# A change to a kernel

A Trainium2 kernel in raw Bass. Each change is traced through the code before it is run; then its result is given, and at the end why.

## The inputs

The reference program's inputs, by name, type and shape:

~~~text
L0_attn_a_x: float32 [4, 512, 256]
L0_attn_a_Wq: float32 [256, 1280]
L0_attn_a_Wdkv: float32 [256, 64]
L0_attn_a_Wkr: float32 [256, 64]
L0_attn_a_Wukv: float32 [64, 512]
L0_attn_a_Wo: float32 [256, 256]
L0_attn_b_residual: float32 [2, 256, 256]
L0_attn_b_W_in: float32 [256, 1344]
L0_attn_b_conv_w: float32 [768, 4]
L0_attn_b_conv_b: float32 [768]
L0_attn_b_A_log: float32 [64]
L0_attn_b_D: float32 [64]
L0_attn_b_dt_bias: float32 [64]
L0_attn_b_norm_w: float32 [512]
L0_attn_b_W_out: float32 [512, 256]
L0_attn_b_mup_vector: float32 [1344]
L0_ffn_W1: float32 [8, 256, 512]
L0_ffn_b1: float32 [8, 512]
L0_ffn_W2: float32 [8, 512, 512]
L0_ffn_b2: float32 [8, 512]
L0_ffn_W3: float32 [8, 512, 256]
L0_ffn_b3: float32 [8, 256]
L0_ffn_Wg: float32 [256, 8]
L0_ffn_bg: float32 [8]
~~~

## The kernel

This version passes the check below. Parts that the changes do not touch are left out, as marked.

~~~python
from contextlib import ExitStack
import numpy as np
import concourse.bass as bass
from concourse import mybir
F32 = mybir.dt.float32
F16 = mybir.dt.float16
BF16 = mybir.dt.bfloat16
I32 = mybir.dt.int32
ALU = mybir.AluOpType
ACT = mybir.ActivationFunctionType
AX = mybir.AxisListType
ds = bass.ds
P = 128
B, S, D = 4, 512, 256
NT = B * S // P
TB = S // P
KD = D // P
EPS = 1e-5
NH, DH, DR, LAT = 16, 16, 64, 64
# ... lines 20 to 33 left out
    def sb(self, name, shape, dt=F32):
        return self.ctx.enter_context(self.nc.sbuf_tensor(f"{self.stage}_{name}", shape, dt))
# ... lines 36 to 44 left out
    def sem(self, name):
        self.sems.append(self.ctx.enter_context(self.nc.semaphore(f"{self.stage}_{name}")))
        return self.sems[-1]
# ... lines 48 to 60 left out
def wait_alone(eng, sem, value, passed):
    eng.wait_ge(sem, value)
    eng.sem_inc(passed, 1)
class Chain:
    def __init__(self, eng, sem, passed=None):
        self.eng, self.sem, self.passed, self.base, self.n = eng, sem, passed, 0, 0
    def __call__(self, ins):
# ... lines 68 to 71 left out
        else:
            wait_alone(self.eng, self.sem, self.base + self.n, self.passed)
# ... lines 74 to 80 left out
class SplitWeights:
# ... lines 82 to 91 left out
    def scalar(self, act, g):
        for i in self.split_at(g):
            act.wait_ge(self.loaded[i], 16)
            act.activation(whole(self.parts[i][1]), whole(self.staged[i]), ACT.Copy).then_inc(self.high_ready, 1)
# ... lines 96 to 102 left out
def layer_norm_stage(nc, stage, X, XN, XTh, XTl, identf, make_alongside=None):
    G = NT // TB
    with ExitStack() as ctx:
# ... lines 106 to 113 left out
        bank = t.banks()
# ... lines 115 to 122 left out
        def _(dve):
            link = Chain(dve, ordered)
            for g in range(G + 1):
                if g < G:
# ... lines 127 to 132 left out
                    dve.tensor_scalar(mv[:, :, 1], mv[:, :, 1], EPS, None, ALU.add).then_inc(var_ready, 1)
# ... lines 134 to 150 left out
        def _(act):
            for g in range(G + 1):
# ... lines 153 to 155 left out
                if g:
                    for k in range(KD):
                        act.wait_ge(xpose_ready, (g - 1) * KD + k + 1)
                        act.activation(XTh[:, k, tok(g - 1)], bank[(g - 1) % 2 * KD + k][:, :], ACT.Copy).then_inc(high_ready, 1)
# ... lines 160 to 179 left out
def constants_stage(nc, x, cos, sin, X, identf, identb, upper_neg, cosT, sinT):
    with ExitStack() as ctx:
# ... lines 182 to 185 left out
        def _(sp):
            sp.dma_start(X[:, :, :], x.rearrange("b (t p) d -> p (b t) d", p=P)).then_inc(loaded, 16)
            sp.dma_start(cosT[:, :], cos).then_inc(loaded, 16)
            sp.dma_start(sinT[:, :], sin).then_inc(loaded, 16)
            sp.wait_ge(loaded, 48)
        @block.gpsimd
        def _(pool):
            pool.memset(identf[:, :], 0.0).then_inc(cleared, 1)
            pool.memset(upper_neg[:, :], 0.0).then_inc(cleared, 1)
            pool.wait_ge(cleared, 2)
            pool.affine_select(out=identf[:, :], in_=identf[:, :], compare_op=ALU.not_equal, fill=1.0, base=0,
                               pattern=[[-1, P]], channel_multiplier=1).then_inc(made, 1)
            pool.affine_select(out=upper_neg[:, :], in_=upper_neg[:, :], compare_op=ALU.is_ge, fill=-1e30, base=0,
                               pattern=[[-1, P]], channel_multiplier=1).then_inc(made, 1)
            pool.wait_ge(made, 2)
# ... lines 201 to 207 stand in the diff
    with ExitStack() as ctx:
        t = Tensors(nc, ctx, "att")
# ... lines 210 to 215 stand in the diff
        v = t.sb("v", [P, 2, TB, NH, 2, DH + 1], F16)
        vh, vl = v[:, :, :, :, 0, :], v[:, :, :, :, 1, :]
        both = t.sb("both", [P, TB, DH])
        prob = t.sb("prob", [P, 2, 10 * P])
        pth, ptl = t.sb("pth", [P, 2, 10 * P], F16), t.sb("ptl", [P, 2, 10 * P], F16)
        nmax = t.sb("nmax", [P, 2, TB])
        rinv = t.sb("rinv", [P, TB])
        O = t.sb("O", [P, 2, TB, D])
        oTh, oTl = t.sb("oTh", [P, KD, S], F16), t.sb("oTl", [P, KD, S], F16)
        zeros = t.sb("zeros", [1, D])
        piece, halves = t.sb("piece", [P, 2, PIECE]), t.sb("halves", [P, 2, 2, PIECE], F16)
        bank = t.banks()
        sem = t.sem
        first_ready, second_ready = sem("first_ready"), sem("second_ready")
# ... lines 230 to 235 stand in the diff
        out_ready, inverted, out_copied = sem("out_ready"), sem("inverted"), sem("out_copied")
        passed, zeros_made, rows_cleared, ones_made = sem("passed"), sem("zeros_made"), sem("rows_cleared"), sem("ones_made")
        piece_in, piece_out = [[sem(f"piece_{what}{i}") for i in range(2)] for what in ("in", "out")]
        nope_out, nope_in = {n: sem(f"{n}_out") for n in ("qn", "kn")}, [sem(f"nope_in{i}") for i in range(2)]
        piece_high, piece_low = sem("piece_high"), sem("piece_low")
# ... lines 241 to 244 left out
        START = [("qn", 0), ("lat", 0), ("kn", 0), ("kr", 0), ("pair", 0), ("pair", 1), ("v", 0)]
        def job_at(g):
            b, h = divmod(g, NH)
            if h % 2 == 0:
                pr = g // 2 + 2
                return ("pair", pr) if pr < NPR else None
            name = {1: "oT", 3: "op", 5: "lat", 7: "qn", 9: "kn", 11: "kr", 13: "v"}.get(h)
            n = b - 1 if h < 5 else b + 1
# ... lines 253 to 259 stand in the diff
            if job in nth_second:
                eng.wait_ge(second_drained, nth_second[job] + 1)
        def moved_by(pr):
            return 16 * 4 * (pr // 2 + 1)
        HALF_IN = 16 * 7
        @block.sync
        def _(sp):
            sp.wait_ge(zeros_made, 1)
            sp.dma_start(xn_rows[0:1, :], zeros[:, :]).then_inc(rows_cleared, 16)
            def load(n):
                e, q = divmod(n, PIECES)
                sp.dma_start(piece[:, n % 2, :], ffn_w[e, q, :, :]).then_inc(piece_in[n % 2], 16)
# ... lines 272 to 276 left out
            def put_nope(job):
# ... lines 278 to 281 left out
                for x, part in enumerate((qnh, qnl) if what == "qn" else (knh, knl)):
                    sp.dma_start(nope[what == "kn", x, :, :].rearrange("(t p) n -> p t n", p=P), part[:, :, :]).then_inc(nope_out[what], 16)
            def get_nope(job, half):
                what, b = job
                heads = slice(half * NH // 2, (half + 1) * NH // 2)
                if b:
                    sp.wait_ge(score_ready, 3 * (b * NH - NH // 2 * (1 - half)))
                sp.wait_ge(nope_out[what], 32 * (b + 1))
                for r, x in enumerate((0, 0, 1) if what == "qn" else (0, 1, 0)):
                    rows = slice(DR + r * DH, DR + (r + 1) * DH)
                    to = Q[rows, heads, 1, :] if what == "qn" else KB[rows, heads, :]
                    sp.dma_start(to, nope[what == "kn", x, half * P:(half + 1) * P, :].rearrange("(h d) n -> d h n", d=DH)
                                 ).then_inc(nope_in[half], 16)
            def get_keys(b, half):
# ... lines 296 to 301 stand in the diff
                    sp.wait_ge(score_ready, 3 * (2 * pr + 2 - NH))
                sp.wait_ge(rope_high, turn["pair", pr] + 1)
                for x in range(2):
                    rows = slice(x * DR, (x + 1) * DR)
                    sp.dma_start(Q[0:DR, 2 * p + x, :, :], pair[rows, pr % 2, 0, :].unsqueeze(1).broadcast_to([DR, 2, S])
                                 ).then_inc(moved[pr % 2], 16)
                sp.wait_ge(rope_low, turn["pair", pr] + 1)
                for x in range(2):
                    rows = slice(x * DR, (x + 1) * DR)
                    sp.dma_start(Q[DR:2 * DR, 2 * p + x, 0, :], pair[rows, pr % 2, 1, :]).then_inc(moved[pr % 2], 16)
# ... lines 312 to 319 stand in the diff
            assemble(1)
            for g in range(NG):
# ... lines 322 to 327 stand in the diff
                    get_nope(("kn", b), 1)
                    get_keys(b, 1)
                if b + 1 < B:
                    if h == 9:
                        put_nope(("qn", b + 1))
# ... lines 333 to 347 left out
        def _(pe):
            def project(out, wh, wl, at, width, b):
                tok = slice(b * S, (b + 1) * S)
                for k in range(KD):
                    ins = product3(pe, out, (wh[:, k, at:at + width], wl[:, k, at:at + width]), (XTh[:, k, tok], XTl[:, k, tok]),
                                   k == 0, k == KD - 1)
                return ins
# ... lines 355 to 370 left out
            def keys(x):
                return product3(pe, bank[x][:, :], (wuh[:, x * P:(x + 1) * P], wul[:, x * P:(x + 1) * P]),
                                (ckh[:, :], ckl[:, :]), True, True)
            def wait_inputs(job):
                what, n = job
                if what in ("kn", "v"):
                    wait_drained(pe, ("lat", n))
                if what == "oT":
                    pe.wait_ge(out_copied, (n + 1) * NH)
                if what == "op":
                    wait_drained(pe, ("oT", n))
            def first_half(job):
                if job is None:
                    return
                what, n = job
# ... lines 386 to 391 stand in the diff
                    ins = project(bank[0][:, :], wxh, wxl, KR_AT, P, n)
                elif what == "lat":
                    ins = project(bank[0][0:LAT, :], wxh, wxl, LAT_AT, LAT, n)
                elif what == "qn":
                    ins = project(bank[0][:, :], wxh, wxl, QN_AT, P, n)
                elif what == "kn":
                    ins = keys(0)
                elif what == "v":
                    ins = values(0)
                elif what == "oT":
                    ins = turn_output(n, 0)
                else:
# ... lines 404 to 418 stand in the diff
                elif what == "kn":
                    ins = keys(1)
                elif what == "v":
                    ins = values(1)
                elif what == "oT":
# ... lines 424 to 427 left out
            def scores(g, u):
                b, h = divmod(g, NH)
                if u == 0 and g % 2 == 0:
                    pe.wait_ge(moved[g // 2 % 2], moved_by(g // 2))
                    pe.wait_ge(rope_high, turn["kr", b] + 1)
                    pe.wait_ge(nope_in[h // (NH // 2)], HALF_IN * (b + 1))
# ... lines 434 to 494 left out
        def _(act):
# ... lines 496 to 501 left out
                                         bias=nmax[:, g % 2, i:i + 1])
                ins.then_inc(prob_ready, 1)
            def high_probs(g, c):
                at, n = chunks[c]
                act.wait_ge(pT_ready, 3 * g + c + 1)
# ... lines 507 to 512 stand in the diff
                    act.wait_ge(first_ready, nth[job] + 1)
                else:
                    act.wait_ge(second_ready, nth_second[job] + 1)
                if what in ("qn", "kn") and n:
                    act.wait_ge(nope_out[what], 32 * n)
                if what == "lat":
                    act.activation(ckh[:, :], bank[0][0:LAT, :], ACT.Copy).then_inc(lat_high, 1)
                elif what == "qn":
                    act.activation(qnh[:, x, :], bank[x][:, :], ACT.Copy).then_inc(qn_high, 1)
                elif what == "kn":
                    act.activation(knh[:, x, :], bank[x][:, :], ACT.Copy, scale=ATT_SCALE).then_inc(kn_high, 1)
                elif what == "v":
                    act.activation(vh[:, n % 2, 2 * x:2 * x + 2, :, 0:DH],
                                   bank[x][:, :].rearrange("p (i h d) -> p i h d", i=2, d=DH), ACT.Copy).then_inc(v_high, 1)
                else:
                    act.activation(oTh[:, x, :], bank[x][:, :], ACT.Copy).then_inc(oT_high, 1)
            def high_rope(job):
# ... lines 530 to 533 left out
                act.wait_ge(summed, r + 1)
# ... lines 535 to 566 left out
        def _(dve):
            dve.memset(zeros[:, :], 0.0).then_inc(zeros_made, 1)
            dve.memset(vh[:, :, :, :, DH:DH + 1], 1.0).then_inc(ones_made, 1)
            dve.memset(vl[:, :, :, :, DH:DH + 1], 0.0).then_inc(ones_made, 1)
# ... lines 571 to 582 left out
            def outputs(g):
                at = g % 2 * 2 * P
                return bank[7][:, at:at + TB * 2 * (DH + 1)].rearrange("p (i x d) -> p i x d", x=2, d=DH + 1)
            def invert_sums(g):
                dve.wait_ge(out_ready, g + 1)
                dve.reciprocal(rinv[:, :].unsqueeze(2), outputs(g)[:, :, 0, DH:DH + 1]).then_inc(inverted, 1)
                dve.tensor_copy(both[:, :, :], outputs(g)[:, :, 1, 0:DH]).then_inc(inverted, 1)
                dve.wait_ge(inverted, 3 * g + 2)
                dve.tensor_tensor(both[:, :, :], outputs(g)[:, :, 0, 0:DH], both[:, :, :], ALU.add).then_inc(inverted, 1)
            def normalise(g):
                b, h = divmod(g, NH)
                dve.wait_ge(inverted, 3 * g + 3)
                dve.tensor_tensor(O[:, b % 2, :, h * DH:(h + 1) * DH], both[:, :, :],
# ... lines 596 to 602 stand in the diff
                        dve.wait_ge(first_ready, nth[job] + 1)
                    else:
                        dve.wait_ge(second_ready, nth_second[job] + 1)
                if what in ("pair", "kr"):
                    r, table = turn[job], sinT if x else cosT
                    if r >= 2:
                        dve.wait_ge(summed, r - 1)
                    to = turned[:, r % 2, x, :]
                    if what == "kr":
                        ins = dve.scalar_tensor_tensor(to, bank[x][:, :], ATT_SCALE, table[:, :], ALU.mult, ALU.mult)
                    else:
                        ins = dve.tensor_tensor(to, bank[x][:, :], table[:, :], ALU.mult)
                elif what == "op":
                    xt = X[:, n * TB + 2 * x:n * TB + 2 * x + 2, :].rearrange("p i d -> p (i d)")
                    ins = dve.tensor_tensor(xt, bank[x][:, :], xt, ALU.add)
                elif what == "lat":
                    dve.wait_ge(lat_high, n + 1)
                    ins = dve.tensor_tensor(ckl[:, :], bank[0][0:LAT, :], ckh[:, :], ALU.subtract)
                elif what == "qn":
                    dve.wait_ge(qn_high, 2 * n + x + 1)
                    ins = dve.tensor_tensor(qnl[:, x, :], bank[x][:, :], qnh[:, x, :], ALU.subtract)
                elif what == "kn":
# ... lines 625 to 627 left out
                elif what == "v":
                    dve.wait_ge(v_high, 2 * n + x + 1)
                    tiles = slice(2 * x, 2 * x + 2)
                    ins = dve.tensor_tensor(vl[:, n % 2, tiles, :, 0:DH], bank[x][:, :].rearrange("p (i h d) -> p i h d", i=2, d=DH),
# ... lines 632 to 635 left out
                ins.then_inc(second_drained if x else first_drained, 1)
# ... lines 637 to 664 left out
                    drain(job, x)
        @block.gpsimd
        def _(pool):
            def sum_rope(job):
                what, n = job
# ... lines 670 to 679 stand in the diff
                if what not in ("pair", "kr"):
                    return
                r = turn[job]
                wait_alone(pool, rope_high, r + 1, passed)
                if what == "kr":
                    if n:
                        for half in range(2):
                            wait_alone(pool, nope_in[half], HALF_IN * n, passed)
                    ins = pool.tensor_tensor(krl[:, :], rope[0:DR, r % 2, :], KA[0:DR, n % 2, :], ALU.subtract)
                else:
                    ins = pool.tensor_tensor(pair[:, n % 2, 1, :], rope[:, r % 2, :], pair[:, n % 2, 0, :], ALU.subtract)
                ins.then_inc(rope_low, 1)
            def high_piece(n):
                wait_alone(pool, piece_in[n % 2], 16 * (n // 2 + 1), passed)
                if n >= 2:
                    wait_alone(pool, piece_out[n % 2], 16 * (n // 2), passed)
                pool.tensor_copy(halves[:, n % 2, 0, :], piece[:, n % 2, :]).then_inc(piece_high, 1)
            def low_piece(n):
                wait_alone(pool, piece_high, n + 1, passed)
# ... lines 699 to 711 left out
def ffn_stage(nc, stage, ins, X, split_w, xn_rows, y_rows, row_moves, c, out):
    G, C = NT // TB, NSLOT * ST // P
    PAIR = TOPK * NT
    identf = c["identf"]
    with ExitStack() as ctx:
        t = Tensors(nc, ctx, stage)
        sb, sem = t.sb, t.sem
# ... lines 719 to 730 left out
        XTh, XTl = (t.at(n, [P, 2, KD, S], F16, second + i * 2 * KD * S * 2) for i, n in enumerate(("XTh", "XTl")))
# ... lines 732 to 739 left out
        tile_start, before, ones = sb("tile_start", [P, NSLOT]), sb("before", [P, P], BF16), sb("ones", [P, P], BF16)
# ... lines 741 to 743 left out
        mask, both = sb("mask", two), sb("both", grid, BF16)
# ... lines 745 to 756 left out
        bank = t.banks()
        loaded, biases = sem("loaded"), sem("biases")
        weights = [sem(f"weights{e}") for e in range(NE)]
# ... lines 760 to 788 left out
        def _(sp):
            sp.dma_start(wg[:, :, :], ins["L0_ffn_Wg"].rearrange("(k p) n -> p k n", p=P)).then_inc(loaded, 16)
            sp.dma_start(bg[:, :], ins["L0_ffn_bg"].unsqueeze(0).broadcast_to([P, NE])).then_inc(loaded, 16)
            def expert(e):
                sp.dma_start(W[:, e * 2 * WCOLS:(e + 1) * 2 * WCOLS], split_w[e, :, :]).then_inc(weights[e], 16)
# ... lines 794 to 801 left out
            sp.dma_start(b3b[:, :, :], ins["L0_ffn_b3"].unsqueeze(0).broadcast_to([P, NE, D])).then_inc(biases, 16)
# ... lines 803 to 807 left out
            for e in range(NE):
                sp.wait_ge(weights[e], 16)
# ... lines 810 to 864 left out
        def _(pe):
            def turn(g):
# ... lines 867 to 931 left out
            def layer3(j):
# ... lines 933 to 935 left out
                for a in range(2):
                    for k in range(KH):
                        rows = slice(a * P, (a + 1) * P)
# ... lines 939 to 954 left out
        def _(act):
# ... lines 956 to 960 left out
            def copy_turned(g):
                if g >= 2:
                    act.wait_ge(logits_ready, g - 1)
                for k in range(KD):
                    act.wait_ge(xpose_ready, g * KD + k + 1)
                    act.activation(XTh[:, g % 2, k, :], bank[g % 2 * KD + k][:, :], ACT.Copy).then_inc(xt_high, 1)
            act.wait_ge(loaded, 32)
            act.activation(wgh[:, :, :], wg[:, :, :], ACT.Copy).then_inc(wg_high, 1)
# ... lines 969 to 988 left out
            def high_in(j):
                act.wait_ge(xT_ready, j + 1)
                act.activation(xTh[:, :, :].rearrange("p k n -> p (k n)"), bank[0][:, :], ACT.Copy).then_inc(xT_high, 1)
# ... lines 992 to 1003 left out
            if out is not None:
                for g in range(G):
                    act.wait_ge(added, (g + 1) * TOPK * TB)
                    act.dma_start(group_rows(out.rearrange("b s d -> (b s) d"), g),
                                  X[:, g * TB:(g + 1) * TB, :]).then_inc(stored, 16)
                act.wait_ge(stored, 16 * G)
        @block.vector
        def _(dve):
            link = Chain(dve, ordered)
            def statistics(g):
# ... lines 1014 to 1020 left out
                dve.tensor_scalar(mv[:, tiles_of, 1], mv[:, tiles_of, 1], EPS, None, ALU.add).then_inc(var_ready, 1)
# ... lines 1022 to 1066 left out
            dve.tensor_tensor(both[:, :, :], mask[:, 0, :, :], mask[:, 1, :, :], ALU.add).then_inc(both_ready, 1)
# ... lines 1068 to 1106 left out
            dve.tensor_tensor(to_rows[:, :], second_f[:, :], place_f[:, :], ALU.add).then_inc(to_ready, 1)
# ... lines 1108 to 1127 left out
            def finish(j, par):
# ... lines 1129 to 1131 left out
                dve.tensor_tensor(y[:, par, :, :], bank[5][:, :].rearrange("p (a d) -> p a d", a=2),
                                  b3b[:, ds(e, 1), :].broadcast_to([P, 2, D]), ALU.add).then_inc(y_ready, 1)
# ... lines 1134 to 1146 left out
            for g in range(G):
                for k in range(TOPK):
# ... lines 1149 to 1152 left out
                    for n in range(TB):
                        dve.scalar_tensor_tensor(X[:, g * TB + n, :], back[:, i % 4, n, :], gate[:, k, g * TB + n:g * TB + n + 1],
                                                 X[:, g * TB + n, :], ALU.mult, ALU.add).then_inc(added, 1)
SH, SP_, SS, SK = 64, 8, 128, 4
CH = 64
SD = SH * SP_
CONV = SD + 2 * SS
CB = CONV // P
PROJ = SD + CONV + SH
XB = SD // P
LOG_TERMS = 8
UNSCALE = 2.0 ** -14
class SsmWeights:
    def __init__(self, t, ins, scratch, wih, wil, conv_w, conv_b, dt_bias, neg_a, d_col):
        self.ins, self.wih, self.wil, self.conv_w, self.conv_b = ins, wih, wil, conv_w, conv_b
# ... lines 1168 to 1173 left out
    def sync(self, sp):
        ins, loaded = self.ins, self.loaded
# ... lines 1176 to 1178 left out
        for half in range(2):
            rows = slice(half * SH, (half + 1) * SH)
            sp.dma_start(self.a_log[rows, :], col("A_log")).then_inc(loaded, 16)
            sp.dma_start(self.dt_bias[rows, :], col("dt_bias")).then_inc(loaded, 16)
# ... lines 1183 to 1198 left out
    def scalar(self, act, g):
        if g == 3:
            act.wait_ge(self.scaled, 1)
            act.activation(self.wih[:, :, :], self.w, ACT.Copy).then_inc(self.high_split, 1)
# ... lines 1203 to 1207 left out
def ssm_out_weights_stage(nc, ins, wo, ident8, picks, select, eps, windows):
    with ExitStack() as ctx:
# ... lines 1210 to 1218 left out
        def _(sp):
            sp.dma_start(wo[:, :, :], ins["L0_attn_b_W_out"].rearrange("(k p) n -> p k n", p=P)).then_inc(loaded, 16)
# ... lines 1221 to 1255 left out
def ssm_project_stage(nc, XTh, XTl, weights, outs, identf):
# ... lines 1257 to 1262 left out
    with ExitStack() as ctx:
        t = Tensors(nc, ctx, "proj")
        sb, sem = t.sb, t.sem
# ... lines 1266 to 1278 left out
        bank = t.banks()
# ... lines 1280 to 1285 left out
        def _(pe):
# ... lines 1287 to 1298 left out
            def project(b):
                tok = ds(b * S, S)
                def conv_block(n):
                    c = ORDER[n]
                    pe.wait_ge(s["tapped"], b * CB + n + 1)
                    for k in range(KD):
                        w = slice(SD + c * P, SD + (c + 1) * P)
                        ins = product3(pe, conv_bank(n)[:, :], (wih[:, k, w], wil[:, k, w]), (XTh[:, k, tok], XTl[:, k, tok]),
                                       k == 0, k == KD - 1)
                    ins.then_inc(s["conv_psum"], 1)
                def gate(c):
                    pe.wait_ge(s["z_done"], b * XB + c + 1)
                    for k in range(KD):
                        w = slice(c * P, (c + 1) * P)
                        ins = product3(pe, bank[3 + c % 2][:, :], (wih[:, k, w], wil[:, k, w]), (XTh[:, k, tok], XTl[:, k, tok]),
                                       k == 0, k == KD - 1)
                    ins.then_inc(s["z_psum"], 1)
                conv_block(0)
                conv_block(1)
                def turn_b():
                    pe.wait_ge(s["silu"], b * CB + 4)
                    pe.wait_ge(s["g_done"], b + 1)
                    for i in range(TB):
                        ins = pe.transpose(bank[7][:, i * P:(i + 1) * P], bc[:, i * P:(i + 1) * P], identf[:, :])
                    ins.then_inc(s["b_psum"], 1)
                def multiply_g():
                    pe.wait_ge(s["silu"], b * CB + 5)
                    pe.wait_ge(s["b_done"], b + 1)
                    for i in range(TB):
                        one = slice(i * P, (i + 1) * P)
                        ins = pe.matmul(bank[7][:, one], bc[:, one], CT[:, ds(b * TB + i, 1), :].rearrange("p a n -> p (a n)"),
                                        start=True, stop=True)
                    ins.then_inc(s["g_psum"], 1)
                for c in range(XB):
                    conv_block(c + 2)
                    gate(c)
                    if c == 1:
                        turn_b()
                    if c == 2:
                        multiply_g()
                pe.wait_ge(s["silu"], b * CB + CB + 3)
                for i in range(TB):
                    pe.wait_ge(s["xt_done"], b * TB + i + 1)
                    for c in range(XB):
                        ins = pe.transpose(bank[5 + i % 2][:, c * P:(c + 1) * P], xc[:, c, i * P:(i + 1) * P], identf[:, :])
                    ins.then_inc(s["xt_psum"], 1)
            def turn(rows, bks, chunks):
# ... lines 1346 to 1361 left out
            pe.wait_ge(s["turned"], 3 * PAIRS)
# ... lines 1363 to 1367 left out
            pe.wait_ge(s["turned"], 5 * PAIRS)
# ... lines 1369 to 1371 left out
        def _(act):
# ... lines 1373 to 1381 left out
            def turned(out, bks, first, chunks):
                for r in range(PAIRS):
                    act.wait_ge(s["turn_psum"], first + r + 1)
                    act.activation(out(r), bank[bks[r]][:, 0:chunks * P].rearrange("p (i b h) -> p b i h", i=chunks, b=2),
                                   ACT.Copy).then_inc(s["turned"], 1)
            def project(b):
                tile = lambda a, i: a[:, ds(b * TB + i, 1), :].rearrange("p a n -> p (a n)")
                def first_tap(n):
# ... lines 1390 to 1392 left out
                    act.activation(taps[:, n % 3, :], bank[n % 3][:, :], ACT.Copy, scale=conv_w[:, c, SK - 1:SK]).then_inc(s["copied"], 1)
# ... lines 1394 to 1413 left out
                for n in range(CB):
# ... lines 1415 to 1419 left out
                    if n == 1:
                        act.wait_ge(s["b_psum"], b + 1)
                        act.activation(Bt[:, ds(b * TB, TB), :].rearrange("p i n -> p (i n)"), bank[7][:, :], ACT.Copy).then_inc(s["b_done"], 1)
                    if n == 2:
                        act.wait_ge(s["g_psum"], b + 1)
                        for par in range(2):
                            rows = slice(par * CH, (par + 1) * CH)
# ... lines 1427 to 1430 left out
                for i in range(TB):
                    act.wait_ge(s["xt_psum"], b * TB + i + 1)
                    act.activation(tile(dtx, i), bank[5 + i % 2][:, :], ACT.Copy).then_inc(s["xt_done"], 1)
# ... lines 1434 to 1438 left out
            for r in range(PAIRS):
                act.wait_ge(s["turn_psum"], PAIRS + r + 1)
                act.activation(Ftok[:, r * S:(r + 1) * S], bank[(7, 0)[r]][:, :], ACT.Copy).then_inc(s["turned"], 1)
# ... lines 1442 to 1447 left out
        def _(dve):
# ... lines 1449 to 1468 left out
            def softplus():
# ... lines 1470 to 1484 left out
                dve.scalar_tensor_tensor(dT, poly, 2.0, u, ALU.mult, ALU.add).then_inc(s["dt_done"], 1)
            def decays():
# ... lines 1487 to 1490 left out
                dve.tensor_tensor_scan(FT[:, :, :].rearrange("p r n -> p (r n)"), dA, starts, 0.0, ALU.mult, ALU.add).then_inc(s["ft_done"], 1)
# ... lines 1492 to 1510 left out
        def _(pool):
# ... lines 1512 to 1515 left out
            wait_alone(pool, s["da_done"], 1, s["passed"])
# ... lines 1517 to 1525 left out
            wait_alone(pool, s["turned"], 5 * PAIRS, s["passed"])
            with pool.Fori(0, NT) as n:
                wait_alone(pool, s["xt_done"], n + 3, s["passed"])
# ... lines 1529 to 1532 left out
        def _(sp):
            for part, (src, done) in enumerate(((hi16, "hi_done"), (lo16, "lo_done"))):
                sp.wait_ge(s[done], 1)
# ... lines 1536 to 1544 left out
def ssm_heads_stage(nc, X, inputs, weights):
    zs, skip, dtx, Bt, G, CT, FT, Etok, dec, piece = inputs
    wo, ident8, picks, select, eps, windows = weights
# ... lines 1548 to 1553 left out
    with ExitStack() as ctx:
        t = Tensors(nc, ctx, "ssm")
        sb, sem = t.sb, t.sem
# ... lines 1557 to 1562 left out
        bank = t.banks(4)
# ... lines 1564 to 1566 left out
        decay_psum, decay_kept, inter_psum, inter_read, mixed = (sem(n) for n in ("decay_psum", "decay_kept", "inter_psum",
# ... lines 1568 to 1570 left out
        ones_done, sum_cleared, passed = sem("ones_done"), sem("sum_cleared"), sem("passed")
# ... lines 1572 to 1585 left out
        def _(pe):
# ... lines 1587 to 1603 left out
            def multiply(p):
# ... lines 1605 to 1610 left out
                for x in range(2):
                    j = 2 * jj + x
                    at, out_rows = AT - j % 4 * SP_, slice(j // 4 * GROUP, (j // 4 + 1) * GROUP)
                    for i in range(TB):
                        for par in range(2):
                            rows = rows_of(par)
# ... lines 1617 to 1645 left out
            def project(b, half):
                pe.wait_ge(gated, b * XB + XB)
                third_free() if half == 0 else fourth_free()
                for i in range(2):
                    at = (2 * half + i) * P
                    for c in range(XB):
                        ins = pe.matmul(bank[2 + half][:, i * D:(i + 1) * D], skip[:, b * XB + c, at:at + P], wo[:, c, :],
                                        start=c == 0, stop=c == XB - 1)
                ins.then_inc(out_psum, 1)
# ... lines 1655 to 1674 left out
        def _(act):
            def window(p):
# ... lines 1677 to 1679 left out
                act.activation(windows[:, p % WINDOWS, :, :, AT:AT + SP_].rearrange("p x i d -> p i x d"),
                               dtx[:, b * TB:(b + 1) * TB, m * 2 * SP_:(m + 1) * 2 * SP_].rearrange("p i (x d) -> p i x d", x=2),
                               ACT.Copy).then_inc(window_done, 1)
            def keep_decay(b, q):
                n = b * XB + q
                act.wait_ge(decay_psum, n + 1)
                if n:
                    act.wait_ge(mixed, n)
                act.activation(carried[:, :], bank[2][:, CH:], ACT.Copy).then_inc(decay_kept, 1)
# ... lines 1689 to 1711 left out
        def _(dve):
            dve.memset(ones[:, :], 1.0).then_inc(ones_done, 1)
            dve.memset(ssum[:, :], 0.0).then_inc(sum_cleared, 1)
            def scan(p):
# ... lines 1716 to 1718 left out
                dve.tensor_tensor_scan(flat(L[:, p % RING, :, :, :]), bank[p % 2][:, :], ident8[:, :], 0.0, ALU.mult,
                                       ALU.add).then_inc(scan_done, 1)
# ... lines 1721 to 1725 left out
            def take_update(b, c):
# ... lines 1727 to 1732 left out
                else:
                    dve.wait_ge(faded, b * (NC - 2) + c)
                    dve.tensor_tensor(states[:, c, :], states[:, c, :], bank[3][:, :], ALU.add).then_inc(state_done, 1)
# ... lines 1736 to 1740 left out
            def read_block(b, q):
                n = b * XB + q
                dve.wait_ge(y_done, b * PAIRS_B + (q // 2 + 1) * 2 * PAIRS_Q)
                dve.wait_ge(mixed, n + 1)
                at = q // 2 * 2
                block_g = skip[:, n, :].rearrange("p (i a n) -> p i a n", i=TB, a=2)
                dve.tensor_tensor(block_g, Y[:, at:at + 2, q % 2, :, :].rearrange("p a i n -> p i a n"), block_g,
                                  ALU.add).then_inc(y_read, 1)
            def read_squares(b, q):
# ... lines 1750 to 1754 left out
                dve.tensor_tensor(ssum[:, :], ssum[:, :], bank[2][:, 0:TB], ALU.add).then_inc(ss_read, 1)
# ... lines 1756 to 1789 left out
        def _(pool):
            def mult(p):
                b = p // PAIRS_B
                wait_alone(pool, scan_done, p + 1, passed)
                if p >= RING:
                    wait_alone(pool, y_done, p - RING + 1, passed)
# ... lines 1796 to 1799 left out
            def weigh(b, i):
                n = b * TB + i
                if n >= 2:
                    wait_alone(pool, upd_psum, min((n - 2) // TB * (NC - 1) + 2 * ((n - 2) % TB) + 2, ((n - 2) // TB + 1) * (NC - 1)), passed)
                pool.tensor_tensor(per_head(edtx[:, n % 2, :]), per_head(dtx[:, n, :]), wide(Etok[:, b, i, :]),
                                   ALU.mult).then_inc(edtx_done, 1)
            def mix(b, q):
                n = b * XB + q
                wait_alone(pool, inter_read, n + 1, passed)
                pool.tensor_tensor(skip[:, n, CH:], skip[:, n, CH:], carried[:, :], ALU.add).then_inc(mixed, 1)
            def gate(b, q):
                n = b * XB + q
                wait_alone(pool, y_read, n + 1, passed)
# ... lines 1813 to 1826 left out
def ssm_layer(nc, ins, X, c):
    with ExitStack() as ctx:
# ... lines 1829 to 1833 left out
        with ExitStack() as inner:
            t = Tensors(nc, inner, "ssmi")
            XTh, XTl = t.sb("XTh", [P, KD, B * S], F16), t.sb("XTl", [P, KD, B * S], F16)
            weights = (t.sb("wih", [P, KD, PROJ], F16), t.sb("wil", [P, KD, PROJ], F16), t.sb("conv_w", [P, CB, SK]),
                       t.sb("conv_b", [P, CB]), t.sb("dt_bias", [P, 1]), t.sb("neg_a", [P, 1]), t.sb("d_col", [P, XB]))
            scratch = inputs[0][:, 0:NT // 2, :].rearrange("p a n -> p (a n)")
            layer_norm_stage(nc, "ln2", X, None, XTh, XTl, c["identf"], lambda t: SsmWeights(t, ins, scratch, *weights))
            ssm_project_stage(nc, XTh, XTl, weights, inputs, c["identf"])
        t = Tensors(nc, ctx, "ssmh")
        weights = (t.sb("wo", [P, XB, D]), t.sb("ident8", [P, S]), t.sb("picks", [P, SH // 2, P], F16),
                   t.sb("select", [P, 2 * XB, P]), t.sb("eps", [P, 1]), t.sb("windows", [P, 2, 2, TB, 7 * SP_]))
        ssm_out_weights_stage(nc, ins, *weights)
        ssm_heads_stage(nc, X, inputs, weights)
def attention_layer(nc, ins, X, c, ffn_w, split_w, nope, xn_rows):
    with ExitStack() as ctx:
        t = Tensors(nc, ctx, "attw")
        identb, upper_neg = t.sb("identb", [P, P], BF16), t.sb("upper_neg", [P, P], BF16)
        cosT, sinT = t.sb("cosT", [P, S]), t.sb("sinT", [P, S])
# ... lines 1852 to 1865 stand in the diff
        t = Tensors(nc, ctx, "main")
        X = t.sb("X", [P, NT, D])
        c = {"identf": t.sb("identf", [P, P])}
        split_w = nc.dram_tensor("split_w", [NE, P, 2 * WCOLS], F16, kind="Internal").ap()
        xn_rows = nc.dram_tensor("xn_rows", [1 + B * S, D], F32, kind="Internal").ap()
        y_rows = nc.dram_tensor("y_rows", [1 + TOPK * B * S + NSLOT * ST // P, D], F32, kind="Internal").ap()
        row_moves = [[[ctx.enter_context(nc.semaphore(f"ffn{n}_{what}{i}")) for i in range(2)]
                      for what in ("xs_loaded", "y_stored")] for n in (1, 2)]
        nope = nc.dram_tensor("nope", [2, 2, NH * DH, S], F16, kind="Internal").ap()
        attention_layer(nc, ins, X, c, ins["ffn_w"], split_w, nope, xn_rows)
        ffn_stage(nc, "ffn1", ins, X, split_w, xn_rows, y_rows, row_moves[0], c, None)
        ssm_layer(nc, ins, X, c)
        ffn_stage(nc, "ffn2", ins, X, split_w, xn_rows, y_rows, row_moves[1], c, out)
def rope_tables():
    inv_freq = np.float32(1.0) / np.power(np.float32(10000.0), np.arange(0, DR, 2, dtype=np.float32) / np.float32(DR))
    freqs = np.arange(S, dtype=np.float32)[:, None] * inv_freq[None, :]
    cos, sin = np.cos(freqs).T, np.sin(freqs).T
    return np.concatenate([cos, cos] * 2), np.concatenate([-sin, sin] * 2)
_INS = ["L0_attn_a_Wo", "L0_attn_b_W_in",
        "L0_attn_b_conv_w", "L0_attn_b_conv_b", "L0_attn_b_A_log", "L0_attn_b_D", "L0_attn_b_dt_bias", "L0_attn_b_norm_w",
        "L0_attn_b_W_out", "L0_attn_b_mup_vector", "L0_ffn_b1", "L0_ffn_b2", "L0_ffn_b3", "L0_ffn_Wg", "L0_ffn_bg"]
def attention_weights(Wq, Wdkv, Wkr, Wukv):
    Wq, Wdkv, Wkr, Wukv = (np.asarray(w) for w in (Wq, Wdkv, Wkr, Wukv))
# ... lines 1889 to 1898 stand in the diff
    return one.reshape(NE, P, PIECES, PIECE).transpose(0, 2, 1, 3)
def kernel(**inputs):
    import concourse.bacc as bacc
    from concourse.bass_utils import run_bass_kernel_spmd as run
    cos, sin = rope_tables()
    arrays = {"x": inputs["L0_attn_a_x"], "cos": cos, "sin": sin} | {n: inputs[n] for n in _INS}
    arrays |= attention_weights(*(inputs[f"L0_attn_a_{n}"] for n in ("Wq", "Wdkv", "Wkr", "Wukv")))
    arrays["ffn_w"] = expert_pieces(inputs["L0_ffn_W1"], inputs["L0_ffn_W2"], inputs["L0_ffn_W3"])
    nc = bacc.Bacc("TRN2", target_bir_lowering=False, num_devices=1)
    given, placed = {}, {}
    for name, a in arrays.items():
        given[f"in_{name}"] = np.ascontiguousarray(a)
# ... lines 1911 to 1916 left out
~~~

## The check

Each version is built for the chip and then run in the instruction-level simulator with its race detector on. The run must end, and the outputs must be finite and agree with the reference within bounds. A version can fail by a data race, a semaphore race, a deadlock, NaN or inf, wrong values, a read of memory that it has not written, or a refusal by the build. The simulator fills memory that was never written with NaN and refuses most reads of bytes that still belong to an earlier tile.

## Change 1, to the kernel above

~~~diff
--- before.py
+++ after.py
@@ -201,7 +201,7 @@
             pool.tensor_copy(identb[:, :], identf[:, :]).then_inc(made, 1)
             pool.wait_ge(made, 3)
 def attention_stage(nc, X, XTh, XTl, weights, identf, identb, upper_neg, cosT, sinT, ffn_w, split_w, nope, xn_rows):
-    (wrh, wrl), (wth, wtl), (wxh, wxl), (wuh, wul), (woh, wol) = weights
+    (wrh, wrl), (wxh, wxl), (wuh, wul), (woh, wol) = weights
     QN_AT, LAT_AT, KR_AT, KT_AT = 0, NH * DH, NH * DH + LAT, NH * DH + LAT + P
     NG, NPR = B * NH, B * NH // 2
     QK = DR + 3 * DH
@@ -210,6 +210,7 @@
         Q, KB = t.sb("Q", [P, NH, 2, S], F16), t.sb("KB", [P, NH, S], F16)
         KA, krl = t.sb("KA", [P, 2, S], F16), t.sb("krl", [DR, S], F16)
         turned, rope = t.sb("turned", [P, 2, 2, S]), t.sb("rope", [P, 2, S])
+        swapped = t.sb("swapped", [P, 2, S])
         pair = t.sb("pair", [P, 2, 2, S], F16)
         qnh, qnl, knh, knl = (t.sb(n, [P, 2, S], F16) for n in ("qnh", "qnl", "knh", "knl"))
         ckh, ckl = t.sb("ckh", [LAT, S], F16), t.sb("ckl", [LAT, S], F16)
@@ -230,6 +231,8 @@
         first_drained, second_drained = sem("first_drained"), sem("second_drained")
         summed, rope_high, rope_low = sem("summed"), sem("rope_high"), sem("rope_low")
         moved = [sem(f"moved{i}") for i in range(2)]
+        swap_ready, swap_in = sem("swap_ready"), [sem(f"swap_in{i}") for i in range(2)]
+        sin_done = sem("sin_done")
         lat_high, qn_high, kn_high, v_high, oT_high = (sem(n) for n in ("lat_high", "qn_high", "kn_high", "v_high", "oT_high"))
         score_ready, max_ready, prob_ready = sem("score_ready"), sem("max_ready"), sem("prob_ready")
         pT_ready, pT_high, pT_low = sem("pT_ready"), sem("pT_high"), sem("pT_low")
@@ -253,7 +256,7 @@
             return (name, n) if name and 0 <= n < B else None
         done = START + [job_at(g) for g in range(NG) if job_at(g)] + [("oT", B - 1), ("op", B - 1)]
         nth = {job: n for n, job in enumerate(done)}
-        nth_second = {job: n for n, job in enumerate(j for j in done if j[0] != "lat")}
+        nth_second = {job: n for n, job in enumerate(j for j in done if j[0] not in ("lat", "pair"))}
         turn = {job: n for n, job in enumerate(j for j in done if j[0] in ("pair", "kr"))}
         def wait_drained(eng, job):
             eng.wait_ge(first_drained, nth[job] + 1)
@@ -296,6 +299,12 @@
                 heads = slice(half * NH // 2, (half + 1) * NH // 2)
                 sp.wait_ge(rope_low, turn["kr", b] + 1)
                 sp.dma_start(KB[0:DR, heads, :], krl[:, :].unsqueeze(1).broadcast_to([DR, NH // 2, S])).then_inc(nope_in[half], 16)
+            def swap_rows(pr):
+                sp.wait_ge(swap_ready, pr + 1)
+                r = turn["pair", pr]
+                for x in range(4):
+                    rows, others = (slice(y * DR // 2, (y + 1) * DR // 2) for y in (x, x ^ 1))
+                    sp.dma_start(swapped[rows, pr % 2, :], turned[others, r % 2, 1, :]).then_inc(swap_in[pr % 2], 16)
             def assemble(pr):
                 p = pr % (NH // 2)
                 if pr >= NH // 2:
@@ -312,8 +321,10 @@
             put_nope(("qn", 0))
             put_nope(("kn", 0))
             get_nope(("qn", 0), 0)
+            swap_rows(0)
             get_keys(0, 0)
             get_nope(("kn", 0), 0)
+            swap_rows(1)
             assemble(0)
             load(0)
             load(1)
@@ -322,6 +333,8 @@
                 b, h = divmod(g, NH)
                 if g % 2 == 0 and g >= 2 and g // 2 + 1 < NPR:
                     assemble(g // 2 + 1)
+                if g % 2 == 0 and g // 2 + 2 < NPR:
+                    swap_rows(g // 2 + 2)
                 if h == 1:
                     get_nope(("qn", b), 1)
                 if h == 3:
@@ -386,6 +399,8 @@
                 wait_inputs(job)
                 if nth[job]:
                     pe.wait_ge(first_drained, nth[job])
+                    if done[nth[job] - 1][0] == "pair":
+                        pe.wait_ge(swap_ready, done[nth[job] - 1][1] + 1)
                 if what == "pair":
                     ins = project(bank[0][:, :], wrh, wrl, n % (NH // 2) * P, P, n // (NH // 2))
                 elif what == "kr":
@@ -404,15 +419,13 @@
                     ins = project_output(0)
                 ins.then_inc(first_ready, 1)
             def second_half(job):
-                if job is None or job[0] == "lat":
+                if job is None or job[0] in ("lat", "pair"):
                     return
                 what, n = job
                 wait_inputs(job)
                 if nth_second[job]:
                     pe.wait_ge(second_drained, nth_second[job])
-                if what == "pair":
-                    ins = project(bank[1][:, :], wth, wtl, n % (NH // 2) * P, P, n // (NH // 2))
-                elif what == "kr":
+                if what == "kr":
                     ins = project(bank[1][:, :], wxh, wxl, KT_AT, P, n)
                 elif what == "qn":
                     ins = project(bank[1][:, :], wxh, wxl, QN_AT + P, P, n)
@@ -507,6 +520,13 @@
                 act.activation(pth[:, g % 2, at:at + n], bank[5 + (3 * g + c) % 2][:, 0:n], ACT.Copy).then_inc(pT_high, 1)
             def high_half(job, x):
                 what, n = job
+                if what == "pair" and x == 0:
+                    r = turn[job]
+                    act.wait_ge(first_ready, nth[job] + 1)
+                    if r >= 2:
+                        act.wait_ge(summed, r - 1)
+                    act.activation(turned[:, r % 2, 1, :], bank[0][:, :], ACT.Copy).then_inc(swap_ready, 1)
+                    return
                 if what not in ("lat", "qn", "kn", "v", "oT") or (what == "lat" and x):
                     return
                 if x == 0:
@@ -596,7 +616,7 @@
                                   rinv[:, :].unsqueeze(2).broadcast_to([P, TB, DH]), ALU.mult).then_inc(out_copied, 1)
             def drain(job, x):
                 what, n = job
-                if what == "lat" and x:
+                if what in ("lat", "pair") and x:
                     return
                 if what in ("pair", "kr", "op"):
                     if x == 0:
@@ -670,10 +690,18 @@
                 if what not in ("pair", "kr"):
                     return
                 r = turn[job]
+                if what == "pair":
+                    wait_alone(pool, swap_in[n % 2], 64 * (n // 2 + 1), passed)
+                    pool.tensor_tensor(swapped[:, n % 2, :], swapped[:, n % 2, :], sinT[:, :], ALU.mult).then_inc(sin_done, 1)
+                    wait_alone(pool, sin_done, n + 1, passed)
                 wait_alone(pool, first_drained, nth[job] + 1, passed)
-                wait_alone(pool, second_drained, nth_second[job] + 1, passed)
+                if what == "kr":
+                    wait_alone(pool, second_drained, nth_second[job] + 1, passed)
                 if r >= 2:
                     wait_alone(pool, rope_high, r - 1, passed)
+                if what == "pair":
+                    pool.tensor_tensor(rope[:, r % 2, :], turned[:, r % 2, 0, :], swapped[:, n % 2, :], ALU.add).then_inc(summed, 1)
+                    return
                 pool.tensor_tensor(rope[:, r % 2, :], turned[:, r % 2, 0, :], turned[:, r % 2, 1, :], ALU.add).then_inc(summed, 1)
             def low_rope(job):
                 what, n = job
@@ -1852,14 +1880,14 @@
         constants_stage(nc, ins["x"], ins["cos"], ins["sin"], X, c["identf"], identb, upper_neg, cosT, sinT)
         pair = lambda name, shape: (t.sb(name + "h", shape, F16), t.sb(name + "l", shape, F16))
         XTh, XTl = pair("XT", [P, KD, B * S])
-        wr, wt, wx = pair("wr", [P, KD, NH * DR]), pair("wt", [P, KD, NH * DR]), pair("wx", [P, KD, NH * DH + LAT + 4 * DR])
+        wr, wx = pair("wr", [P, KD, NH * DR]), pair("wx", [P, KD, NH * DH + LAT + 4 * DR])
         wu, wo = pair("wu", [LAT, NH * 2 * DH]), pair("wo", [P, KD, D])
         rows = lambda a: a.rearrange("(k p) n -> p k n", p=P)
         parts = [
-            (rows(ins["att_turned"][0]), *wr), (rows(ins["att_turned"][1]), *wt), (rows(ins["att_mixed"]), *wx),
+            (rows(ins["att_rope"]), *wr), (rows(ins["att_mixed"]), *wx),
             (ins["att_up"], *wu), (rows(ins["L0_attn_a_Wo"]), *wo)]
         layer_norm_stage(nc, "ln0", X, None, XTh, XTl, c["identf"], lambda t: SplitWeights(t, parts))
-        attention_stage(nc, X, XTh, XTl, (wr, wt, wx, wu, wo), c["identf"], identb, upper_neg, cosT, sinT, ffn_w,
+        attention_stage(nc, X, XTh, XTl, (wr, wx, wu, wo), c["identf"], identb, upper_neg, cosT, sinT, ffn_w,
                         split_w, nope, xn_rows)
 def build(nc, ins, out):
     with ExitStack() as ctx:
@@ -1889,10 +1917,9 @@
     q = Wq.reshape(D, NH, HD)
     rope, nope = q[:, :, DH:], q[:, :, :DH].reshape(D, NH * DH)
     swap = lambda w: np.concatenate([w[..., HALF:], w[..., :HALF]], axis=-1)
-    turned = np.stack([rope.reshape(D, NH * DR), swap(rope).reshape(D, NH * DR)])
     mixed = np.concatenate([nope, Wdkv, Wkr, Wkr, swap(Wkr), swap(Wkr)], axis=1)
     up = Wukv.reshape(LAT, NH, 2, DH).transpose(0, 2, 1, 3).reshape(LAT, 2 * NH * DH)
-    return {"att_turned": turned, "att_mixed": mixed, "att_up": up}
+    return {"att_rope": rope.reshape(D, NH * DR), "att_mixed": mixed, "att_up": up}
 def expert_pieces(W1, W2, W3):
     rows = lambda w: np.asarray(w).reshape(NE, -1, P, w.shape[2]).transpose(0, 2, 1, 3).reshape(NE, P, -1)
     one = np.concatenate([rows(W1), rows(W2), rows(W3)], axis=2)
~~~

### Trace

1. Hunks in order.
 - Unpack: `wth, wtl` go.
 - New buffer `swapped` [P, 2, S] fp32.
 - New semaphores `swap_ready`, `swap_in[0..1]`, `sin_done`.
 - `nth_second` drops pairs.
 - SP gains `swap_rows`: four 32-row DMAs from `turned[.., r % 2, 1, :]` to `swapped[.., pr % 2, :]`.
 - It is called before `get_keys(0, 0)`, before `assemble(0)` and at even g.
 - PE: `first_half` also waits on `swap_ready` after a pair; `second_half` skips pairs.
 - ACT: `high_half` copies bank 0 into `turned[.., 1, :]` for a pair.
 - DVE: `drain` skips x = 1 of a pair.
 - Pool: `sum_rope` multiplies `swapped` by `sinT`, then adds.
 - Host and weights: `att_turned` becomes `att_rope`; `parts` shrinks from five entries to four.

2. Weights and space. `wt` held two tensors of KD*1024*2 = 4096 B per partition, 8192 B in all; `swapped` costs 2*512*4 = 4096 B. The total falls. `rope.reshape(D, NH * DR)` is 2-D, which suits `rows`. The bodies of `SplitWeights` that spread parts over g are left out, so whether four parts fit them is not visible.

3. Are the values the same? The old second product used `swap(rope)`, which exchanges the halves of each 64-wide head. A pair's 128 output rows are two heads, so four blocks of 32; `x ^ 1` gives 0←1, 1←0, 2←3, 3←2, the same exchange. `sinT` has blocks [-sin, sin, -sin, sin], multiplied after the exchange as before. The ACT copy from fp32 PSUM to fp32 `turned` is unscaled. The values agree.

4. Turns. START order is qn0, lat0, kn0, kr0, pair0, pair1, v0, so nth is 0..6. Turns are kr0 = 0, pair0 = 1, pair1 = 2, and pair2 (job of g = 0) = 3. `nth_second`: qn0 = 0, kn0 = 1, kr0 = 2, v0 = 3. PE, DVE and `wait_drained` all take this map, and all of them now skip a pair's second half: `if job is None or job[0] in ("lat", "pair")` and `if what in ("lat", "pair") and x`. The second counts stay in step. For a pair, `sum_rope` no longer waits on `second_drained`; its replacement is `swap_in`. No printed code looks up `nth_second` of a pair.

5. Can bank 0 be overwritten while ACT still copies? The job after pair0 is pair1: `pe.wait_ge(first_drained, 5)` covers the DVE multiply, and `pe.wait_ge(swap_ready, 1)` the ACT copy. v0 after pair1 waits for 6 and 2. ACT copies pairs in order, so n + 1 counts correctly in a middle trip and at the last, pair 31 (32). Both readers are finished before the write.

6. Reuse of `turned[:, r % 2, 1, :]`. pair0 (r = 1) is the first use of slot 1. pair1 (r = 2) follows kr0 in slot 0 and waits `summed >= 1`, which comes after Pool's add for kr0. pair2 (r = 3) waits `summed >= 2`: Pool added pair0 only after `swap_in[0] >= 64`, so all four DMAs had read slot 1. A later kr written by DVE waits `summed >= r - 1`, behind the same DMAs of turn r - 2. Closed by the `summed` waits.

7. Reuse of `swapped` and `swap_in`. pair2's DMAs write `swapped[:, 0, :]` after `swap_ready >= 3`; ACT raised that after `summed >= 2`, which comes from Pool's add reading slot 0 for pair0. In general the turn of pr + 2 is at least the turn of pr plus 2, so `summed >= r - 1` includes that add. By the same chain no increment of pr + 2 can precede Pool's passed wait for pr. Waits are 64 for pair0 and pair1, 128 for pair2, 1024 for pair31; each demands the full 4 * 16 of every issued batch. The Trainium skill's DMA page says that only the full count shows landed data and warns against sharing a semaphore among transfers in flight; here the awaited total covers every transfer issued. No partial count is read.

8. Pool's own order. The product is written in place on `swapped`, then `wait_alone(pool, sin_done, n + 1, passed)` precedes the add. `turned[.., 0, :]` is covered by `first_drained`. All operands are SBUF fp32 [P, S], legal for this engine. `rope` keeps its `rope_high` wait.

9. Does SP deadlock at the start? `swap_rows(0)` needs ACT's pair0 copy, hence PE job 4, hence DVE's drain of kr0. None of these needs `get_keys(0, 0)`, which SP does next. `get_keys(0, 0)` needs `rope_low >= 1`; even if Pool put pair0's sum ahead of kr0's low part, the DMAs for it are already issued. `swap_rows(1)` needs `summed >= 1` and PE's pair1, neither dependent on `assemble(0)`. `assemble(0)` then needs pair0's high and low parts, whose inputs exist. No cycle appears in the printed lines.

10. In the loop, g = 0 issues `swap_rows(2)` for the job of g = 0. g = 2 does `assemble(2)`, then `swap_rows(3)` for the job of g = 2. `assemble(2)` waits for the low part of pair2, whose DMAs went out at g = 0. A middle trip, g = 26 (b = 1, h = 10): `assemble(14)`, then `swap_rows(15)`; `assemble(14)` waits for 3 * 14 score chunks, long past. The last is g = 58: 58 // 2 + 2 = 31; at g = 60 the guard gives 32 < 32, false, matching `job_at`. The ACT, PE and Pool driving loops are left out, so the interleaving with the piece loads is not visible; SP issues the swap ahead of the later waits shown in a trip.

11. Is ACT's branch reached? `high_half` already returned for unlisted jobs, which suggests that callers pass every job, but the call site is left out.

12. Does a bank conflict arise between readers? For a pair both ACT (`activation(turned..., bank[0]...)`) and DVE (`tensor_tensor(to, bank[x]..., table...)`) wait for `first_ready` and, if r >= 2, for an older `summed`; nothing orders the two. For qn, DVE waits on `qn_high`, so this overlap is new. The Trainium skill's PSUM page says that two engines reading one bank and quadrant at once collide on silicon. The bytes are only read by both, so no ordinary data race exists. Whether the detector counts two reads is not printed. `outputs(g)` alternates two halves of bank 7 by g % 2, a layout that pays only if PE may fill one half while DVE reads the other; that hints at checks by bytes rather than by bank, though PE's waits there are left out.

13. Weighing. Order, counts, values and slot reuse close on printed lines. The riskiest new access is the unordered pair of reads of bank 0: its later overwrite is closed by `pe.wait_ge(swap_ready, ...)`, but the mutual overlap is closed by no line and remains a hazard for hardware. In a check that looks for conflicting data accesses, the version is expected to pass; a bank conflict is the main alternative.

Verdict before the run: it passes the check (chance of passing: 66 in 100).

### Result

The version failed with a data race.

~~~text
PsumBankConflict: PSUM bank conflict (core 0): Activation READ(att_bank0) and the earlier DVE READ(att_bank0) both use PSUM bank 0, partitions 0-31, and nothing orders them: the earlier instruction is DVE instruction #79 and engine Activation is only synchronized with DVE instructions through #78.
Prior Instruction I-6224 : DVE TensorTensor wait:S[att_first_ready]>=5 out=[dt.float32@att_turned_set+1024:[[2048, 128], [1, 512]]] in=[dt.float32@att_bank0_set:[[512, 128], [1, 512]], dt.float32@attw_cosT_set:[[512, 128], [1, 512]]] op=AluOpType.mult  update:S[att_first_drained]++1
Current Instruction I-5104 : ACT Activation wait:S[att_first_ready]>=5 out=[dt.float32@att_turned_set+1536:[[2048, 128], [1, 512]]] in=[dt.float32@att_bank0_set:[[512, 128], [1, 512]], 0, 1, 0] func=ActivationFunctionType.Copy  update:S[att_swap_ready]++1
~~~

## Trying a fix

Step 12 found it: I-6224 on DVE and I-5104 on ACT both read `att_bank0` after only `att_first_ready` >= 5, the job pair 0. A repair can order them; a DVE wait on `swap_ready` matches the order qn already uses, ACT first.

~~~diff
--- before.py
+++ after.py
@@ -626,4 +626,6 @@
                 if what in ("pair", "kr"):
                     r, table = turn[job], sinT if x else cosT
+                    if what == "pair":
+                        dve.wait_ge(swap_ready, n + 1)
                     if r >= 2:
                         dve.wait_ge(summed, r - 1)
~~~

ACT raises `swap_ready` when its copy of pair n is complete, so the DVE product now starts after that read; both stay ahead of PE's next write of bank 0. ACT's copy needs only `first_ready` and an older `summed`, so these lines close no cycle. The counts match pair numbers. The remaining risk is a deadlock in the left-out driving loops, or a second fault around the swap DMAs or piece loads that the early stop hid. Chance of passing: 77 in 100.

The patched version passed the check.

The pass confirms that ordering the two readers removes the conflict and that this run met neither the deadlock nor the second fault the forecast feared; it was not run on a chip. The patch cures the fault and gives up the overlap of ACT's copy with DVE's product for a pair; DVE now also stands behind whatever ACT does before that copy. The other place would be ACT's branch, waiting on `first_drained`; that was not tested. PE's own `swap_ready` wait after a pair now looks redundant, also untested.

## Why change 1 failed

The deciding rule is on the Trainium skill's PSUM page: two engines may not use one bank and quadrant at once, reads against reads included. Before the change, DVE alone drained both halves of a pair. A chip would be harmed if the reads overlapped: the page measured ScalarE and VectorE reads raising `PSUM_COLLISION`, mostly with wrong data. This kernel on a chip: not run.

The trace in hindsight. Step 12 found the exact pair and cited the rule, then set it aside: "The bytes are only read by both, so no ordinary data race exists. Whether the detector counts two reads is not printed." The page counts reads against reads, and step 13 names a bank conflict as the main alternative, so the pair should have weighed more.

The guess that bank 7's halves hint "at checks by bytes" rested on PE's waits that are left out. The qn and v drains wait on `qn_high` and `v_high`, but those waits also order the subtraction's operand, so they prove nothing about the checker either way.

Step 13 called the overlap "a hazard for hardware" yet forecast a pass. Step 5 is right for the later PE write, but those waits order PE behind the two readers, not the readers themselves. In the patched version DVE's wait on `swap_ready` supplies that order.

To carry over. When a change adds a second engine that reads or writes a PSUM bank, look for an order between the two engines' accesses themselves, by one wait or a chain of waits; a shared wait on the producer, or the next writer's wait on both, does not order them, and two accesses by different engines to one bank and quadrant collide if they overlap in time, even when both are reads.
